# A change to a kernel

A Trainium2 kernel in raw Bass. Each change is traced through the code before it is run; then its result is given, and at the end why.

## The inputs

From the reference program:

~~~python
kernel_name = 'mk_decoder_postln_d1_seqx_r8_868f24'
~~~

The reference program's inputs, by name, type and shape:

~~~text
x: float32 [128, 64, 128]
ctx_1024: float32 [128, 64, 128]
L0_attn_q_proj: float32 [128, 128]
L0_attn_k_proj: float32 [128, 128]
L0_attn_v_proj: float32 [128, 128]
L0_attn_o_proj: float32 [128, 128]
L0_xattn_W_Q: float32 [16, 128, 8]
L0_xattn_W_K: float32 [16, 128, 8]
L0_xattn_W_V: float32 [16, 128, 8]
L0_xattn_g_w: float32 [128, 128]
L0_xattn_g_b: float32 [128]
L0_xattn_out_w: float32 [128, 128]
L0_xattn_out_b: float32 [128]
L0_ffn_expert_sel: float32 [32, 128]
L0_ffn_keys: float32 [32, 128, 64]
L0_ffn_values: float32 [32, 64, 128]
~~~

## The kernel

This version passes the check below. Parts that the changes do not touch are left out, as marked.

~~~python
import concourse.bass as bass
from concourse import mybir
from contextlib import ExitStack
def decoder_layer(nc: bass.Bass, x, ctx_in, q_proj, k_proj, v_proj, o_proj, W_Q, W_K, W_V, g_w, g_b,
                  out_w, out_b, expert_sel, keys, values, consts, out):
    f32, f32r = mybir.dt.float32, mybir.dt.float32r
    ALU = mybir.AluOpType
    ACT = mybir.ActivationFunctionType
    AX = mybir.AxisListType
    BATCH, S, D = x.shape
    H, _, HD = W_Q.shape
    E, _, F = keys.shape
    P = 128
    TOK = 512
    TILES = BATCH * S // TOK
    PAIRS = TOK // P
    SEQS = TOK // S
    QUADS = 4
    BLOCKS = E * F // P
    TOP = 4
    GATE_PARTS = (0, 2, 4, 8)
    MAX8 = 8
    SCALE = float(HD) ** -0.5
# ... lines 24 to 26 left out
    gate_rows = nc.dram_tensor("gate_rows", (E, TOK), f32, kind="Internal").ap()
    stack = ExitStack()
    with stack:
        def sb(name, shape, dtype=f32):
            return stack.enter_context(nc.sbuf_tensor(name, shape, dtype))
        def ps(name):
            return stack.enter_context(nc.psum_tensor(name, [P, 512], f32))
        def sem(name):
            return stack.enter_context(nc.semaphore(name))
        const = sb("const", [P, consts.shape[1]])
        col = [0]
        def part(n):
            col[0] += n
            return const[:, col[0] - n:col[0]]
        ident = part(P)
# ... lines 42 to 44 left out
        q_cos, q_sin, k_cos, k_sin = part(S), part(S), part(S), part(S)
# ... lines 46 to 50 left out
        wqT, wkT, wvT, woT, wgT, wouT, selT = (wT[:, n, :] for n in range(7))
        wq2, wk2, wv2 = sb("wq2", [P, P]), sb("wk2", [P, P]), sb("wv2", [P, P])
        wq2r, wk2r = sb("wq2r", [P, P]), sb("wk2r", [P, P])
# ... lines 54 to 71 left out
        x1_tok, x1T = sb("x1_tok", [P, PAIRS, D]), sb("x1T", [P, TOK])
        c_tok, cT = sb("c_tok", [P, PAIRS, D]), sb("cT", [P, TOK])
        x1b_tok = sb("x1b_tok", [P, PAIRS, D])
        k2c, k2s, q2c, q2s = sb("k2c", [P, TOK]), sb("k2s", [P, TOK]), sb("q2c", [P, TOK]), sb("q2s", [P, TOK])
# ... lines 76 to 82 left out
        x2_tok, x2T = sb("x2_tok", [P, PAIRS, D]), sb("x2T", [P, TOK])
        x2T_hi, x2T_lo = sb("x2T_hi", [P, TOK], f32r), sb("x2T_lo", [P, TOK], f32r)
        sel_e, sel_d = sb("sel_e", [P, PAIRS, E]), sb("sel_d", [P, PAIRS, E])
# ... lines 86 to 90 left out
        x2c_tok = sb("x2c_tok", [P, PAIRS, D])
        hidden = [sb(f"hidden{n}", [P, TOK]) for n in range(2)]
        yT, out_tok = sb("yT", [P, TOK]), sb("out_tok", [P, PAIRS, D])
        h_tok = [sb(f"h{n}_tok", [P, PAIRS, D]) for n in range(3)]
# ... lines 95 to 99 left out
        A = [ps("attn0"), ps("attn1")]
        R = [ps("ret0"), ps("ret1")]
        M = ps("third")
        HB = [ps("hid0"), ps("hid1")]
        Y = ps("expert_sum")
# ... lines 105 to 110 left out
        pe_xT, pe_k, pe_q, xT_set, kT_set, qT_set = (sem(n) for n in (
            "pe_xT", "pe_k", "pe_q", "xT_set", "kT_set", "qT_set"))
# ... lines 113 to 119 left out
        pe_cT, cT_set, x1b_set, pe_k2, k2_set, pe_q2, q2_set = (sem(n) for n in (
            "pe_cT", "cT_set", "x1b_set", "pe_k2", "k2_set", "pe_q2", "q2_set"))
        k2_mul, q2_mul, q2_exp_set, pe_v2, v2_set = (sem(n) for n in (
            "k2_mul", "q2_mul", "q2_exp_set", "pe_v2", "v2_set"))
# ... lines 124 to 129 left out
        pe_out, pe_x2T, x2T_set, pe_sel, sel_exp, sel_add, sel_inv = (sem(n) for n in (
            "pe_out", "pe_x2T", "x2T_set", "pe_sel", "sel_exp", "sel_add", "sel_inv"))
# ... lines 132 to 135 left out
        keys_split, x2T_split = sem("keys_split"), sem("x2T_split")
        x2c_set, pe_hid, hid_set, pe_y, yT_set, pe_ytok = (sem(n) for n in (
            "x2c_set", "pe_hid", "hid_set", "pe_y", "yT_set", "pe_ytok"))
        h_set = [sem(f"h{n}_set") for n in range(3)]
        st_set, mo_set = [sem(f"st{n}_set") for n in range(3)], [sem(f"mo{n}_set") for n in range(3)]
        ln_set, rs_set = [sem(f"ln{n}_set") for n in range(3)], [sem(f"rs{n}_set") for n in range(3)]
        x1_set, x2_set, out_set = sem("x1_set"), sem("x2_set"), sem("out_set")
        stored = sem("stored")
        block = stack.enter_context(nc.Block())
        def over_tiles(engine, turn):
            turn(0, None, None, None)
            turn(1, 0, None, None)
            turn(2, 1, 0, None)
            with engine.Fori(3, TILES) as i:
                turn(i, i - 1, i - 2, i - 3)
            turn(None, TILES - 1, TILES - 2, TILES - 3)
            turn(None, None, TILES - 1, TILES - 2)
            turn(None, None, None, TILES - 1)
        def after(engine, semaphore, value):
            if not isinstance(value, int) or value > 0:
                engine.wait_ge(semaphore, value)
        def wait_apart(engine, fixed, count, semaphore, value):
            engine.wait_ge(fixed, count)
            engine.wait_ge(semaphore, value)
        FILL = [("pair0", "scores", 0), ("pair0", "sims", 0), ("pair0", "ret", 0), ("pair0", "weighted", 2),
                ("pair1", "scores", 1), ("pair1", "sims", 1), ("pair1", "ret", 1), ("pair1", "weighted", 0),
                ("pair2", "scores", 1), ("pair2", "sims", 1), ("pair2", "ret", 1), ("pair2", "weighted", 1),
                ("pair3", "scores", 1), ("pair3", "sims", 1), ("pair3", "ret", 1), ("pair3", "weighted", 0),
                ("joint", "begin", 1), ("joint", "inverse", 1), ("joint", "project", 1), ("joint", "variance", 1)]
        assert sum(n for _, _, n in FILL) == BLOCKS
        def blocks_at(part_, step):
            at = 0
            for p_, s_, n in FILL:
                if (p_, s_) == (part_, step):
                    return range(at, at + n)
                at += n
        @block.sync
        def _(sp):
            sp.sem_inc(stored, 16)
            sp.dma_start(const[:, :], consts).then_inc(consts_in, 16)
            sp.dma_start(x_tok[:, :, :], x_tiles[0]).then_inc(x_in, 16)
            for n, w in enumerate((q_proj, k_proj, v_proj, o_proj, g_w, out_w)):
# ... lines 178 to 189 left out
            def turn(a, t, f, g, more_x=True, more_c=True):
# ... lines 191 to 193 left out
                if a is not None and more_x:
                    sp.wait_ge(pe_xT, a + 1)
                    sp.wait_ge(xr_set, a + 1)
                    sp.dma_start(x_tok[:, :, :], x_tiles[a + 1]).then_inc(x_in, 16)
                if f is not None:
                    sp.wait_ge(gatesT_set, f + 1)
                    sp.dma_start(gate_rows.rearrange("e (c p) -> c e p", c=PAIRS),
                                 gatesT[:, :]).then_inc(gates_out, 16)
                    sp.wait_ge(gates_out, 16 * f + 16)
                    rows = gate_rows.rearrange("(b two) t -> two b t", two=2)
                    for n, k in enumerate(GATE_PARTS):
                        end = (GATE_PARTS + (BLOCKS,))[n + 1]
                        for half in range(2):
                            sp.dma_start(gate_bc[F * half:F * half + F, k:end, :],
                                         rows[half:half + 1, k:end].broadcast_to([F, end - k, TOK])
                                         ).then_inc(gates_in[n], 16)
                if g is not None:
                    sp.wait_ge(out_set, 4 * g + 4)
                    sp.dma_start(out_tiles[g], out_tok[:, :, :]).then_inc(stored, 16)
            turn(0, None, None, None)
            turn(1, 0, None, None)
# ... lines 215 to 223 left out
        def _(pe):
# ... lines 225 to 229 left out
            def turned(dst, tok):
                for c in range(PAIRS):
                    last = tr(dst[:, c * P:(c + 1) * P], tok[:, c, :], ident)
                return last
            def token_values(src, w, dst):
                for c in range(PAIRS):
                    last = mm(dst[:, c * P:(c + 1) * P], src[:, c * P:(c + 1) * P], w, start=True, stop=True)
                return last
            def weighted_values(p, weights, dst):
                for b in range(2):
                    for e in range(2):
                        for q in range(QUADS):
                            last = mm(dst[32 * q:32 * q + 32, b * S:(b + 1) * S],
                                      v_pad[:, b, p * QUADS + q, 2 * e:2 * e + 2, :],
                                      weights(b, 2 * q + e), start=(e == 0), stop=(e == 1))
                return last
            def retained_values(p, dst):
                for q in range(2):
                    for head in range(4):
                        for half in range(2):
                            last = mm(dst[64 * half:64 * half + 64, q * S:(q + 1) * S],
                                      v2_pad[:, p, 2 * half + q, head * 64:head * 64 + 64],
                                      simT[half][:, (4 * q + head) * S:(4 * q + head + 1) * S],
                                      start=(head == 0), stop=(head == 3))
                return last
            def hidden_of(f, k):
                if k == 0:
                    pe.wait_ge(h_set[2], f + 1)
                    pe.wait_ge(x2T_split, 2 * f + 2)
                if k == 1:
                    pe.wait_ge(gatesT_set, f + 1)
                if k >= 2:
                    pe.wait_ge(hid_set, 16 * f + k - 1)
                hi, lo = keys_hi[:, k * P:(k + 1) * P], keys_lo[:, k * P:(k + 1) * P]
                mm(HB[k % 2][:, :], hi, x2T_hi[:, :], start=True, stop=False)
                mm(HB[k % 2][:, :], hi, x2T_lo[:, :], start=False, stop=False)
                mm(HB[k % 2][:, :], lo, x2T_hi[:, :], start=False, stop=True).then_inc(pe_hid, 1)
            def to_experts(f, k):
                if k >= 1:
                    hidden_of(f, k)
                    from_experts(f, k - 1)
            def from_experts(f, k):
                if k == 0:
                    pe.wait_ge(yT_set, f + 1)
                pe.wait_ge(hid_set, 16 * f + k + 1)
                mm(Y[:, :], vals_sb[:, k, :], hidden[k % 2][:, :],
                   start=(k == 0), stop=(k == BLOCKS - 1)).then_inc(pe_y, 1)
            def turn(a, t, f, g):
                def fill(part_, step):
                    tile = g if part_ == "joint" else f
                    if tile is not None:
                        for k in blocks_at(part_, step):
                            to_experts(tile, k)
# ... lines 283 to 289 left out
                if t is not None:
                    pe.wait_ge(attnT_set, t + 1)
                    pe.wait_ge(raw_set, 4 * t + 4)
                    for c in range(PAIRS):
                        last = mm(A[0][:, c * P:(c + 1) * P], attnT[:, c * P:(c + 1) * P], woT,
                                  start=True, stop=True)
                    last.then_inc(pe_o, 1)
                fill("joint", "project")
                if f is not None:
                    pe.wait_ge(sq_set, f + 1)
                    mm(R[1][:, :], head_mean, ret_sq[:, :], start=True, stop=True).then_inc(pe_var, 1)
                fill("joint", "variance")
                if a is not None:
                    pe.wait_ge(x_in, 16 * a + 16)
                    after(pe, h_set[0], a)
                    turned(A[0], x_tok).then_inc(pe_xT, 1)
                if g is not None:
                    from_experts(g, BLOCKS - 1)
                if t is not None:
                    pe.wait_ge(c_in, 16 * t + 16)
                    after(pe, ret_set, 4 * t)
                    turned(R[0], c_tok).then_inc(pe_cT, 1)
                if a is not None:
                    pe.wait_ge(xT_set, a + 1)
                    if f is not None:
                        pe.wait_ge(gate_set, f + 1)
                    mm(M[:, :], wqT, xT[:, :], start=True, stop=True).then_inc(pe_q, 1)
                    mm(A[0][:, :], wkT, xT[:, :], start=True, stop=True).then_inc(pe_k, 1)
                if t is not None:
                    pe.wait_ge(cT_set, t + 1)
                    mm(R[0][:, :], wk2[:, :], cT[:, :], start=True, stop=True).then_inc(pe_k2, 1)
                if f is not None:
                    pe.wait_ge(gvar_set, f + 1)
                    pe.wait_ge(gated_set, f + 1)
                    for c in range(PAIRS):
                        last = mm(R[1][:, c * P:(c + 1) * P], gated[:, c * P:(c + 1) * P], wouT,
                                  start=True, stop=True)
                    last.then_inc(pe_out, 1)
                if t is not None:
                    pe.wait_ge(x1_set, 4 * t + 4)
                    turned(A[1], x1_tok).then_inc(pe_x1T, 1)
                if g is not None:
                    pe.wait_ge(yT_set, g + 2)
                    for c in range(PAIRS):
                        last = tr(HB[0][:, c * P:(c + 1) * P], yT[:, c * P:(c + 1) * P], ident)
                    last.then_inc(pe_ytok, 1)
                if a is not None:
                    pe.wait_ge(kT_set, a + 1)
                    token_values(xT, wvT, A[0]).then_inc(pe_v, 1)
                if t is not None:
                    if f is not None:
                        pe.wait_ge(h_set[1], f + 1)
                    mm(R[1][:, :], wk2r[:, :], cT[:, :], start=True, stop=True).then_inc(pe_k2, 1)
                if t is not None:
                    pe.wait_ge(x1T_set, t + 1)
                    mm(Y[:, :], wq2r[:, :], x1T[:, :], start=True, stop=True)
                    if g is not None:
                        pe.wait_ge(h_set[2], g + 2)
                    mm(HB[0][:, :], wq2[:, :], x1T[:, :], start=True, stop=True).then_inc(pe_q2, 1)
                if f is not None:
                    pe.wait_ge(x2_set, 4 * f + 4)
                    turned(HB[1], x2_tok).then_inc(pe_x2T, 1)
                if t is not None:
                    pe.wait_ge(k2_mul, 2 * t + 1)
                    token_values(cT, wv2c[:, :], R[0]).then_inc(pe_v2, 1)
                if a is not None:
                    pe.wait_ge(v_set, 4 * a + 4)
                    pe.wait_ge(k_exp_set, 4 * a + 1)
                if f is not None:
                    pe.wait_ge(x2T_set, f + 1)
                    for c in range(PAIRS):
                        last = mm(HB[1][:, c * E:(c + 1) * E], x2T[:, c * P:(c + 1) * P], selT[:, 0:E],
                                  start=True, stop=True)
                    last.then_inc(pe_sel, 1)
                for p in range(PAIRS):
                    if a is not None:
                        if p == 0:
                            wait_apart(pe, w_rot, 4, qT_set, a + 1)
                        else:
                            wait_apart(pe, w_rot, 4, raw_set, 4 * a + p)
                        for b in range(2):
                            for half in range(2):
                                rows = slice(64 * half, 64 * half + 64)
                                last = mm(A[half][b * S:(b + 1) * S, :], qT[rows, (2 * p + b) * S:(2 * p + b + 1) * S],
                                          k_exp[rows, p % 2, :, b * S:(b + 1) * S], start=True, stop=True)
                        last.then_inc(pe_scores, 1)
                    if t is not None and p == 0:
                        if a is not None:
                            pe.wait_ge(qT_set, a + 1)
                        mm(M[:, :], wgT, x1T[:, :], start=True, stop=True).then_inc(pe_gate, 1)
                        pe.wait_ge(q2_exp_set, 4 * t + 1)
                        pe.wait_ge(v2_set, 2 * t + 2)
                        pe.wait_ge(k2_set, t + 1)
                    if f is not None and p == 0:
                        pe.wait_ge(gates_set, f + 1)
                        tr(HB[1][:, 0:P], gates[:, :, :], ident).then_inc(pe_gates, 1)
                    fill(f"pair{p}", "scores")
                    if t is not None:
                        if p > 0:
                            wait_apart(pe, w_rot, 4, ret_set, 4 * t + p)
                        for b in range(2):
                            for half in range(2):
                                rows = slice(64 * half, 64 * half + 64)
                                last = mm(R[half][b * S:(b + 1) * S, :], k2T[rows, (2 * p + b) * S:(2 * p + b + 1) * S],
                                          q2_exp[rows, p % 2, :, b * S:(b + 1) * S], start=True, stop=True)
                        last.then_inc(pe_sim, 1)
                    if f is not None and p == 0:
                        hidden_of(f, 0)
                    fill(f"pair{p}", "sims")
                    if a is not None:
                        for half in range(2):
                            pe.wait_ge(exp_set, 8 * a + 2 * p + half + 1)
                            for n in range(4):
                                last = tr(A[half][:, n * P:(n + 1) * P], probs[half][:, n * P:(n + 1) * P], ident)
                            last.then_inc(pe_probsT, 1)
                    if t is not None:
                        pe.wait_ge(decayed, 8 * t + 2 * p + 2)
                        retained_values(p, R[0]).then_inc(pe_ret, 1)
                    fill(f"pair{p}", "ret")
# ... lines 409 to 413 left out
                            pe.wait_ge(k_exp_set, 4 * a + p + 2)
                        weighted_values(p, lambda b, hp: probsT[hp // 4][
                            :, (hp % 4) * P + b * S:(hp % 4) * P + (b + 1) * S], A[0]).then_inc(pe_attn, 1)
                    fill(f"pair{p}", "weighted")
            pe.wait_ge(w_copied, 2)
            pe.wait_ge(w_rot, 4)
            pe.wait_ge(w_mean, 3)
# ... lines 421 to 425 left out
        def _(act):
# ... lines 427 to 439 left out
            def values_out():
                for h2 in range(2):
                    d = slice(HD * h2, HD * h2 + HD)
                    for b in range(2):
                        own = A[0][S * b:S * b + S, :].rearrange("p (n e d) -> p n e d", e=2, d=16)
                        run(v_pad[64 * h2:64 * h2 + 64, b, :, 0:4:3, d], own[:, :, :, d], ACT.Copy).then_inc(v_set, 1)
            def root(n, i):
                act.wait_ge(mo_set[n], 4 * i + 4)
                run(var_ln[n][:, :], moments[n][:, :, 1:2].rearrange("p c o -> p (c o)"), ACT.Ln,
                    bias=eps).then_inc(ln_set[n], 1)
                act.wait_ge(ln_set[n], i + 1)
                run(rstd[n][:, :], var_ln[n][:, :], ACT.Exp, scale=-0.5).then_inc(rs_set[n], 1)
            def turn(a, t, f, g):
# ... lines 453 to 457 left out
                if f is not None:
                    act.wait_ge(pe_var, f + 1)
                    run(grs[:, :], R[1][:, :], ACT.Ln, bias=eps).then_inc(gvar_set, 1)
                    act.wait_ge(gvar_set, f + 1)
                    run(grs[:, :], grs[:, :], ACT.Exp, scale=-0.5).then_inc(grs_set, 1)
                if a is not None:
                    act.wait_ge(pe_xT, a + 1)
                    run(xT[:, :], A[0][:, :], ACT.Copy).then_inc(xT_set, 1)
                if t is not None:
                    act.wait_ge(pe_cT, t + 1)
                    run(cT[:, :], R[0][:, :], ACT.Copy).then_inc(cT_set, 1)
                if g is not None:
                    act.wait_ge(pe_y, 16 * g + 16)
                    run(yT[:, :], Y[:, :], ACT.Copy).then_inc(yT_set, 1)
                if a is not None:
                    act.wait_ge(pe_k, a + 1)
                    run(kT[:, :], A[0][:, :], ACT.Copy).then_inc(kT_set, 1)
                    act.wait_ge(pe_q, a + 1)
                    run(qT[:, :], M[:, :], ACT.Copy).then_inc(qT_set, 1)
                if t is not None:
                    act.wait_ge(pe_x1T, t + 1)
                    run(x1T[:, :], A[1][:, :], ACT.Copy).then_inc(x1T_set, 1)
                if a is not None:
                    act.wait_ge(pe_v, a + 1)
                    values_out()
                if f is not None:
                    root(1, f)
                if f is not None:
                    act.wait_ge(pe_x2T, f + 1)
                    run(x2T[:, :], HB[1][:, :], ACT.Copy).then_inc(x2T_set, 1)
                    act.wait_ge(pe_sel, f + 1)
                    run(sel_e[:, :, :], HB[1][:, 0:PAIRS * E], ACT.Exp, scale=-1.0).then_inc(sel_exp, 1)
                if t is not None:
                    act.wait_ge(pe_v2, t + 1)
                    for b in range(2):
                        rows = slice(S * b, S * b + S)
                        own = v2_pad[rows, :, :, :].rearrange("p c n (h w) -> p (c n) h w", w=72)
                        run(own[:, :, :, 32 * b:32 * b + HD],
                            R[0][rows, :].rearrange("p (m h d) -> p m h d", h=4, d=HD), ACT.Copy).then_inc(v2_set, 1)
                if a is not None:
                    act.wait_ge(x_in, 16 * a + 16)
                    after(act, h_set[0], a)
                    run(xr_tok[:, :, :], x_tok[:, :, :], ACT.Copy).then_inc(xr_set, 1)
                if f is not None:
                    act.wait_ge(x2T_set, f + 1)
                    run(x2T_hi[:, :], x2T[:, :], ACT.Copy).then_inc(x2T_split, 1)
                if t is not None:
                    act.wait_ge(pe_gate, t + 1)
                    run(sw[:, :], M[:, :], ACT.Exp, scale=-1.0, bias=gb_neg[:, :]).then_inc(sw_exp, 1)
                if f is not None:
                    act.wait_ge(pe_gates, f + 1)
                    after(act, gates_out, 16 * f)
                    run(gatesT[:, :], HB[1][:, 0:P], ACT.Copy).then_inc(gatesT_set, 1)
                for p in range(PAIRS):
                    if a is not None:
                        for half in range(2):
                            act.wait_ge(shifted, 8 * a + 2 * p + half + 1)
                            run(probs[half][:, :], probs[half][:, :], ACT.Exp, scale=SCALE).then_inc(exp_set, 1)
                    if a is not None:
                        for half in range(2):
                            act.wait_ge(pe_probsT, 8 * a + 2 * p + half + 1)
                            run(probsT[half][:, :], A[half][:, :], ACT.Copy).then_inc(probsT_set, 1)
                    if t is not None and p == 0:
                        act.wait_ge(sw_exp, t + 1)
                        run(sw[:, :], sw[:, :], ACT.Ln, bias=one).then_inc(sw_log, 1)
                        act.wait_ge(sw_log, t + 1)
                        run(sw[:, :], sw[:, :], ACT.Exp, scale=-1.0).then_inc(sw_inv, 1)
                    if t is not None:
                        act.wait_ge(pe_ret, 4 * t + p + 1)
                        run(ret_sep[:, p * P:(p + 1) * P], R[0][:, 0:P], ACT.Copy).then_inc(ret_set, 1)
                    if a is not None:
                        act.wait_ge(pe_attn, 4 * a + p + 1)
# ... lines 530 to 534 left out
        def _(dve):
# ... lines 536 to 561 left out
            def norm_stats(n, i):
                for c in range(PAIRS):
                    v.bn_stats(stats[n][:, c, :], h_tok[n][:, c, :]).then_inc(st_set[n], 1)
                dve.wait_ge(st_set[n], 4 * i + 4)
                v.memset(spare[:, :], 0.0)
                for c in range(PAIRS):
                    v.bn_aggr(moments[n][:, c, :], stats[n][:, c, :]).then_inc(mo_set[n], 1)
            def norm_apply(n, i, dst, done):
                dve.wait_ge(mo_set[n], 4 * i + 4)
                dve.wait_ge(rs_set[n], i + 1)
                for c in range(PAIRS):
                    v.tensor_scalar(dst[:, c, :], h_tok[n][:, c, :], moments[n][:, c, 0:1], rstd[n][:, c:c + 1],
                                    ALU.subtract, ALU.mult).then_inc(done, 1)
            def gate_block(f, k):
                if k in GATE_PARTS:
                    dve.wait_ge(gates_in[GATE_PARTS.index(k)], 32 * f + 32)
                dve.wait_ge(pe_hid, 16 * f + k + 1)
                if k >= 2:
                    dve.wait_ge(pe_y, 16 * f + k - 1)
                v.scalar_tensor_tensor(out=hidden[k % 2][:, :], in0=HB[k % 2][:, :], scalar=0.0,
                                       in1=gate_bc[:, k, :], op0=ALU.max, op1=ALU.mult).then_inc(hid_set, 1)
            def over_seqs(ap):
                return ap.rearrange("p (a t) -> p a t", a=1).broadcast_to([P, SEQS, S])
            def seqs(ap):
                return ap.rearrange("p (a t) -> p a t", t=S)
            def toks(bank):
                return bank[:, :].rearrange("p (c d) -> p c d", c=PAIRS)
            def turn(a, t, f, g):
                def fill(part_, step):
                    tile = g if part_ == "joint" else f
                    if tile is not None:
                        for k in blocks_at(part_, step):
                            gate_block(tile, k)
# ... lines 595 to 613 left out
                if f is not None:
# ... lines 615 to 625 left out
                    dve.wait_ge(retT_set, 8 * f + 8)
                    v.tensor_tensor(gated[:, :], gated[:, :], gateT[:, :], ALU.mult).then_inc(gated_set, 1)
                if t is not None:
                    dve.wait_ge(pe_k2, 2 * t + 1)
                    after(dve, k2_set, t)
                    v.tensor_tensor(seqs(k2c[:, :]), seqs(R[0][:, :]), over_seqs(k_cos), ALU.mult).then_inc(k2_mul, 1)
                if f is not None:
                    dve.wait_ge(pe_out, f + 1)
                    dve.wait_ge(x1b_set, f + 1)
                    v.tensor_tensor(h_tok[1][:, :, :], toks(R[1]), x1b_tok[:, :, :], ALU.add).then_inc(h_set[1], 1)
                    dve.wait_ge(h_set[1], f + 1)
                    norm_stats(1, f)
                if g is not None:
                    dve.wait_ge(pe_ytok, g + 1)
                    dve.wait_ge(x2c_set, g + 1)
                    v.tensor_tensor(h_tok[2][:, :, :], toks(HB[0]), x2c_tok[:, :, :], ALU.add).then_inc(h_set[2], 1)
                if f is not None:
                    norm_apply(1, f, x2_tok, x2_set)
                if t is not None:
                    dve.wait_ge(pe_k2, 2 * t + 2)
                    v.tensor_tensor(seqs(k2s[:, :]), seqs(R[1][:, :]), over_seqs(k_sin), ALU.mult).then_inc(k2_mul, 1)
                    dve.wait_ge(pe_q2, t + 1)
                    v.tensor_tensor(seqs(q2c[:, :]), seqs(HB[0][:, :]), over_seqs(q_cos), ALU.mult).then_inc(q2_mul, 1)
                    v.tensor_tensor(seqs(q2s[:, :]), seqs(Y[:, :]), over_seqs(q_sin), ALU.mult).then_inc(q2_mul, 1)
                if f is not None:
                    dve.wait_ge(sel_exp, f + 1)
                    v.tensor_scalar(sel_d[:, :, :], sel_e[:, :, :], 1.0, None, ALU.add).then_inc(sel_add, 1)
                    dve.wait_ge(sel_add, f + 1)
                    v.reciprocal(sel_g[:, :, 0:E], sel_d[:, :, :]).then_inc(sel_inv, 1)
# ... lines 655 to 663 left out
                    dve.wait_ge(matched, 4 * f + 4)
                    v.tensor_tensor(gates[:, :, :], sel_g[:, :, 0:E], sel_m[:, :, 0:E],
                                    ALU.subtract).then_inc(gates_set, 1)
                for p in range(PAIRS):
                    if a is not None:
                        dve.wait_ge(pe_scores, 4 * a + p + 1)
                        for half in range(2):
                            n = 8 * a + 2 * p + half
                            after(dve, sum_set, n - 1)
                            v.tensor_tensor(seqs(probs[half][:, :]), seqs(A[half][:, :]), over_seqs(causal),
                                            ALU.add).then_inc(masked, 1)
                            dve.wait_ge(masked, n + 1)
                            v.tensor_reduce(row_max[:, half, :], seqs(probs[half][:, :]), axis=AX.X,
                                            op=ALU.max).then_inc(max_set, 1)
                    fill(f"pair{p}", "scores")
                    if t is not None:
                        dve.wait_ge(pe_sim, 4 * t + p + 1)
                        for half in range(2):
                            v.tensor_tensor(simT[half][:, :], R[half][:, :], decay[:, 8 * half * S:8 * (half + 1) * S],
                                            ALU.mult).then_inc(decayed, 1)
                    if g is not None and p == 0:
                        dve.wait_ge(h_set[2], g + 2)
                        norm_stats(2, g)
                    fill(f"pair{p}", "sims")
                    if a is not None:
                        for half in range(2):
                            dve.wait_ge(exp_set, 8 * a + 2 * p + half + 1)
                            v.tensor_reduce(row_sum[:, p, half, :], seqs(probs[half][:, :]), axis=AX.X,
                                            op=ALU.add).then_inc(sum_set, 1)
                    fill(f"pair{p}", "ret")
                    if a is not None and p == PAIRS - 1:
                        dve.wait_ge(sum_set, 8 * a + 8)
                        v.reciprocal(row_inv[:, :, :],
                                     row_sum[:, :, :, :].rearrange("p c g j -> p c (g j)")).then_inc(inv_set, 1)
                    fill(f"pair{p}", "weighted")
                    if t is not None and p == 0:
                        dve.wait_ge(sw_inv, t + 1)
                        v.scalar_tensor_tensor(out=gateT[:, :], in0=M[:, :], scalar=gb[:, :], in1=sw[:, :],
                                               op0=ALU.add, op1=ALU.mult).then_inc(gate_set, 1)
                    if g is not None and p == 0:
                        dve.wait_ge(stored, 16 * g + 16)
# ... lines 705 to 707 left out
        def _(pool):
# ... lines 709 to 713 left out
            def expand(src, p, dst, done):
                heads = src[:, p * P:(p + 1) * P].rearrange("p (a t) -> p a t", a=1).broadcast_to([P, 8, P])
                pick = head_pick.rearrange("p (a t) -> p a t", t=1).broadcast_to([P, 8, P])
                gp.tensor_tensor(dst[:, p % 2, :, :], heads, pick, ALU.mult).then_inc(done, 1)
            def turn(a, t, f, g):
# ... lines 719 to 733 left out
                for p in range(PAIRS):
                    if a is not None:
                        for half in range(2):
                            pool.wait_ge(max_set, 8 * a + 2 * p + half + 1)
                            top = row_max[:, half, :].rearrange("p (a o) -> p a o", o=1).broadcast_to([P, 8, S])
                            s = probs[half][:, :].rearrange("p (a t) -> p a t", t=S)
# ... lines 740 to 742 left out
                    if t is not None and p + 2 < PAIRS:
                        pool.wait_ge(pe_sim, 4 * t + p + 1)
                        expand(q2T, p + 2, q2_exp, q2_exp_set)
                    if a is not None and p + 2 < PAIRS:
                        expand(kT, p + 2, k_exp, k_exp_set)
                    if t is not None and p == 1:
                        pool.wait_ge(x1_set, 4 * t + 4)
                        if f is not None:
                            pool.wait_ge(x2_set, 4 * f + 4)
                        gp.tensor_tensor(x1b_tok[:, :, :], x1_tok[:, :, :],
                                         ob[:, :].rearrange("p (a d) -> p a d", a=1).broadcast_to([P, PAIRS, D]),
                                         ALU.add).then_inc(x1b_set, 1)
                    if f is not None and p == 1:
                        if t is None:
                            pool.wait_ge(x2_set, 4 * f + 4)
                        gp.tensor_copy(x2c_tok[:, :, :], x2_tok[:, :, :]).then_inc(x2c_set, 1)
                if a is not None:
                    wait_apart(pool, bias_in, 32, inv_set, a + 1)
# ... lines 761 to 764 left out
def constant_table():
    import numpy as np
    P, S, H, HD = 128, 64, 16, 8
# ... lines 768 to 776 left out
    scale = base[None, :] ** power[:, None]
# ... lines 778 to 786 left out
_INS = ["x", "ctx_1024", "L0_attn_q_proj", "L0_attn_k_proj", "L0_attn_v_proj", "L0_attn_o_proj",
        "L0_xattn_W_Q", "L0_xattn_W_K", "L0_xattn_W_V", "L0_xattn_g_w", "L0_xattn_g_b",
        "L0_xattn_out_w", "L0_xattn_out_b", "L0_ffn_expert_sel", "L0_ffn_keys", "L0_ffn_values"]
def kernel(**inputs):
# ... lines 791 to 797 left out
    for name, a in named:
        arrays[f"in_{name}"] = a
        args.append(nc.dram_tensor(f"in_{name}", a.shape, mybir.dt.from_np(a.dtype), kind="ExternalInput").ap())
    args.append(nc.dram_tensor("out_0", inputs["x"].shape, mybir.dt.float32, kind="ExternalOutput").ap())
# ... lines 802 to 805 left out
~~~

## The check

Each version is built for the chip and then run in the instruction-level simulator with its race detector on. The run must end, and the outputs must be finite and agree with the reference within bounds. A version can fail by a data race, a semaphore race, a deadlock, NaN or inf, wrong values, a read of memory that it has not written, or a refusal by the build. The simulator fills memory that was never written with NaN and refuses most reads of bytes that still belong to an earlier tile. The race detector takes semaphore waits and drains, with what follows from them, as order. Queue order serves between TensorE's matmuls and transposes, except in the row-tile case below; on another engine it does not order a compute instruction's write after an earlier compute instruction's read, whatever the distance. It also counts as data races, when nothing orders them, two engines on one PSUM bank and 32-partition quadrant, reads included; two matmuls from different row tiles of one tiling mode into one bank and quadrant; and two Pool instructions in which different Q7 cores both read or both write the same 16 partitions, the cores being counted from each operand's start partition. A wait on an engine's compute instruction covers its earlier compute instructions. Most reads of SBUF or PSUM bytes last written under another tensor's name are refused, padding included.

## Change 1, to the kernel above

~~~diff
--- before.py
+++ after.py
@@ -157,11 +157,11 @@
         def wait_apart(engine, fixed, count, semaphore, value):
             engine.wait_ge(fixed, count)
             engine.wait_ge(semaphore, value)
-        FILL = [("pair0", "scores", 0), ("pair0", "sims", 0), ("pair0", "ret", 0), ("pair0", "weighted", 2),
+        FILL = [("pair0", "scores", 0), ("pair0", "sims", 0), ("pair0", "ret", 0), ("pair0", "weighted", 1),
                 ("pair1", "scores", 1), ("pair1", "sims", 1), ("pair1", "ret", 1), ("pair1", "weighted", 0),
                 ("pair2", "scores", 1), ("pair2", "sims", 1), ("pair2", "ret", 1), ("pair2", "weighted", 1),
                 ("pair3", "scores", 1), ("pair3", "sims", 1), ("pair3", "ret", 1), ("pair3", "weighted", 0),
-                ("joint", "begin", 1), ("joint", "inverse", 1), ("joint", "project", 1), ("joint", "variance", 1)]
+                ("joint", "begin", 0), ("joint", "inverse", 1), ("joint", "project", 1), ("joint", "variance", 1), ("joint", "late", 1), ("joint", "after", 1)]
         assert sum(n for _, _, n in FILL) == BLOCKS
         def blocks_at(part_, step):
             at = 0
@@ -203,6 +203,8 @@
                     rows = gate_rows.rearrange("(b two) t -> two b t", two=2)
                     for n, k in enumerate(GATE_PARTS):
                         end = (GATE_PARTS + (BLOCKS,))[n + 1]
+                        if g is not None and n == len(GATE_PARTS) - 1:
+                            sp.wait_ge(yT_set, f + 1)
                         for half in range(2):
                             sp.dma_start(gate_bc[F * half:F * half + F, k:end, :],
                                          rows[half:half + 1, k:end].broadcast_to([F, end - k, TOK])
@@ -303,8 +305,6 @@
                     pe.wait_ge(x_in, 16 * a + 16)
                     after(pe, h_set[0], a)
                     turned(A[0], x_tok).then_inc(pe_xT, 1)
-                if g is not None:
-                    from_experts(g, BLOCKS - 1)
                 if t is not None:
                     pe.wait_ge(c_in, 16 * t + 16)
                     after(pe, ret_set, 4 * t)
@@ -328,11 +328,6 @@
                 if t is not None:
                     pe.wait_ge(x1_set, 4 * t + 4)
                     turned(A[1], x1_tok).then_inc(pe_x1T, 1)
-                if g is not None:
-                    pe.wait_ge(yT_set, g + 2)
-                    for c in range(PAIRS):
-                        last = tr(HB[0][:, c * P:(c + 1) * P], yT[:, c * P:(c + 1) * P], ident)
-                    last.then_inc(pe_ytok, 1)
                 if a is not None:
                     pe.wait_ge(kT_set, a + 1)
                     token_values(xT, wvT, A[0]).then_inc(pe_v, 1)
@@ -342,13 +337,16 @@
                     mm(R[1][:, :], wk2r[:, :], cT[:, :], start=True, stop=True).then_inc(pe_k2, 1)
                 if t is not None:
                     pe.wait_ge(x1T_set, t + 1)
-                    mm(Y[:, :], wq2r[:, :], x1T[:, :], start=True, stop=True)
-                    if g is not None:
-                        pe.wait_ge(h_set[2], g + 2)
-                    mm(HB[0][:, :], wq2[:, :], x1T[:, :], start=True, stop=True).then_inc(pe_q2, 1)
+                    if a is not None:
+                        pe.wait_ge(qT_set, a + 1)
+                    mm(M[:, :], wq2[:, :], x1T[:, :], start=True, stop=True).then_inc(pe_q2, 1)
+                fill("joint", "late")
                 if f is not None:
                     pe.wait_ge(x2_set, 4 * f + 4)
-                    turned(HB[1], x2_tok).then_inc(pe_x2T, 1)
+                    turned(A[1], x2_tok).then_inc(pe_x2T, 1)
+                if t is not None:
+                    pe.wait_ge(k2_mul, 2 * t + 2)
+                    mm(R[1][:, :], wq2r[:, :], x1T[:, :], start=True, stop=True).then_inc(pe_q2, 1)
                 if t is not None:
                     pe.wait_ge(k2_mul, 2 * t + 1)
                     token_values(cT, wv2c[:, :], R[0]).then_inc(pe_v2, 1)
@@ -358,13 +356,15 @@
                 if f is not None:
                     pe.wait_ge(x2T_set, f + 1)
                     for c in range(PAIRS):
-                        last = mm(HB[1][:, c * E:(c + 1) * E], x2T[:, c * P:(c + 1) * P], selT[:, 0:E],
+                        last = mm(A[1][:, c * E:(c + 1) * E], x2T[:, c * P:(c + 1) * P], selT[:, 0:E],
                                   start=True, stop=True)
                     last.then_inc(pe_sel, 1)
                 for p in range(PAIRS):
                     if a is not None:
                         if p == 0:
                             wait_apart(pe, w_rot, 4, qT_set, a + 1)
+                            if f is not None:
+                                pe.wait_ge(sel_exp, f + 1)
                         else:
                             wait_apart(pe, w_rot, 4, raw_set, 4 * a + p)
                         for b in range(2):
@@ -373,15 +373,19 @@
                                 last = mm(A[half][b * S:(b + 1) * S, :], qT[rows, (2 * p + b) * S:(2 * p + b + 1) * S],
                                           k_exp[rows, p % 2, :, b * S:(b + 1) * S], start=True, stop=True)
                         last.then_inc(pe_scores, 1)
+                    if g is not None and p == 0:
+                        for k in blocks_at("joint", "after"):
+                            to_experts(g, k)
                     if t is not None and p == 0:
-                        if a is not None:
-                            pe.wait_ge(qT_set, a + 1)
+                        pe.wait_ge(q2_mul, 2 * t + 2)
                         mm(M[:, :], wgT, x1T[:, :], start=True, stop=True).then_inc(pe_gate, 1)
                         pe.wait_ge(q2_exp_set, 4 * t + 1)
                         pe.wait_ge(v2_set, 2 * t + 2)
                         pe.wait_ge(k2_set, t + 1)
                     if f is not None and p == 0:
                         pe.wait_ge(gates_set, f + 1)
+                        if g is not None:
+                            pe.wait_ge(hid_set, 16 * g + 16)
                         tr(HB[1][:, 0:P], gates[:, :, :], ident).then_inc(pe_gates, 1)
                     fill(f"pair{p}", "scores")
                     if t is not None:
@@ -393,8 +397,8 @@
                                 last = mm(R[half][b * S:(b + 1) * S, :], k2T[rows, (2 * p + b) * S:(2 * p + b + 1) * S],
                                           q2_exp[rows, p % 2, :, b * S:(b + 1) * S], start=True, stop=True)
                         last.then_inc(pe_sim, 1)
-                    if f is not None and p == 0:
-                        hidden_of(f, 0)
+                    if g is not None and p == 0:
+                        from_experts(g, BLOCKS - 1)
                     fill(f"pair{p}", "sims")
                     if a is not None:
                         for half in range(2):
@@ -402,6 +406,11 @@
                             for n in range(4):
                                 last = tr(A[half][:, n * P:(n + 1) * P], probs[half][:, n * P:(n + 1) * P], ident)
                             last.then_inc(pe_probsT, 1)
+                    if g is not None and p == 0:
+                        pe.wait_ge(yT_set, g + 2)
+                        for c in range(PAIRS):
+                            last = tr(HB[0][:, c * P:(c + 1) * P], yT[:, c * P:(c + 1) * P], ident)
+                        last.then_inc(pe_ytok, 1)
                     if t is not None:
                         pe.wait_ge(decayed, 8 * t + 2 * p + 2)
                         retained_values(p, R[0]).then_inc(pe_ret, 1)
@@ -414,6 +423,8 @@
                             pe.wait_ge(k_exp_set, 4 * a + p + 2)
                         weighted_values(p, lambda b, hp: probsT[hp // 4][
                             :, (hp % 4) * P + b * S:(hp % 4) * P + (b + 1) * S], A[0]).then_inc(pe_attn, 1)
+                    if f is not None and p == 0:
+                        hidden_of(f, 0)
                     fill(f"pair{p}", "weighted")
             pe.wait_ge(w_copied, 2)
             pe.wait_ge(w_rot, 4)
@@ -466,9 +477,6 @@
                 if t is not None:
                     act.wait_ge(pe_cT, t + 1)
                     run(cT[:, :], R[0][:, :], ACT.Copy).then_inc(cT_set, 1)
-                if g is not None:
-                    act.wait_ge(pe_y, 16 * g + 16)
-                    run(yT[:, :], Y[:, :], ACT.Copy).then_inc(yT_set, 1)
                 if a is not None:
                     act.wait_ge(pe_k, a + 1)
                     run(kT[:, :], A[0][:, :], ACT.Copy).then_inc(kT_set, 1)
@@ -484,9 +492,9 @@
                     root(1, f)
                 if f is not None:
                     act.wait_ge(pe_x2T, f + 1)
-                    run(x2T[:, :], HB[1][:, :], ACT.Copy).then_inc(x2T_set, 1)
+                    run(x2T[:, :], A[1][:, :], ACT.Copy).then_inc(x2T_set, 1)
                     act.wait_ge(pe_sel, f + 1)
-                    run(sel_e[:, :, :], HB[1][:, 0:PAIRS * E], ACT.Exp, scale=-1.0).then_inc(sel_exp, 1)
+                    run(sel_e[:, :, :], A[1][:, 0:PAIRS * E], ACT.Exp, scale=-1.0).then_inc(sel_exp, 1)
                 if t is not None:
                     act.wait_ge(pe_v2, t + 1)
                     for b in range(2):
@@ -498,9 +506,6 @@
                     act.wait_ge(x_in, 16 * a + 16)
                     after(act, h_set[0], a)
                     run(xr_tok[:, :, :], x_tok[:, :, :], ACT.Copy).then_inc(xr_set, 1)
-                if f is not None:
-                    act.wait_ge(x2T_set, f + 1)
-                    run(x2T_hi[:, :], x2T[:, :], ACT.Copy).then_inc(x2T_split, 1)
                 if t is not None:
                     act.wait_ge(pe_gate, t + 1)
                     run(sw[:, :], M[:, :], ACT.Exp, scale=-1.0, bias=gb_neg[:, :]).then_inc(sw_exp, 1)
@@ -508,11 +513,19 @@
                     act.wait_ge(pe_gates, f + 1)
                     after(act, gates_out, 16 * f)
                     run(gatesT[:, :], HB[1][:, 0:P], ACT.Copy).then_inc(gatesT_set, 1)
+                if f is not None:
+                    act.wait_ge(x2T_set, f + 1)
+                    if g is not None:
+                        act.wait_ge(pe_hid, 16 * g + 16)
+                    run(x2T_hi[:, :], x2T[:, :], ACT.Copy).then_inc(x2T_split, 1)
                 for p in range(PAIRS):
                     if a is not None:
                         for half in range(2):
                             act.wait_ge(shifted, 8 * a + 2 * p + half + 1)
                             run(probs[half][:, :], probs[half][:, :], ACT.Exp, scale=SCALE).then_inc(exp_set, 1)
+                    if g is not None and p == 0:
+                        act.wait_ge(pe_y, 16 * g + 16)
+                        run(yT[:, :], Y[:, :], ACT.Copy).then_inc(yT_set, 1)
                     if a is not None:
                         for half in range(2):
                             act.wait_ge(pe_probsT, 8 * a + 2 * p + half + 1)
@@ -635,18 +648,19 @@
                     v.tensor_tensor(h_tok[1][:, :, :], toks(R[1]), x1b_tok[:, :, :], ALU.add).then_inc(h_set[1], 1)
                     dve.wait_ge(h_set[1], f + 1)
                     norm_stats(1, f)
-                if g is not None:
-                    dve.wait_ge(pe_ytok, g + 1)
-                    dve.wait_ge(x2c_set, g + 1)
-                    v.tensor_tensor(h_tok[2][:, :, :], toks(HB[0]), x2c_tok[:, :, :], ALU.add).then_inc(h_set[2], 1)
                 if f is not None:
                     norm_apply(1, f, x2_tok, x2_set)
                 if t is not None:
                     dve.wait_ge(pe_k2, 2 * t + 2)
                     v.tensor_tensor(seqs(k2s[:, :]), seqs(R[1][:, :]), over_seqs(k_sin), ALU.mult).then_inc(k2_mul, 1)
-                    dve.wait_ge(pe_q2, t + 1)
-                    v.tensor_tensor(seqs(q2c[:, :]), seqs(HB[0][:, :]), over_seqs(q_cos), ALU.mult).then_inc(q2_mul, 1)
-                    v.tensor_tensor(seqs(q2s[:, :]), seqs(Y[:, :]), over_seqs(q_sin), ALU.mult).then_inc(q2_mul, 1)
+                    dve.wait_ge(pe_q2, 2 * t + 1)
+                    v.tensor_tensor(seqs(q2c[:, :]), seqs(M[:, :]), over_seqs(q_cos), ALU.mult).then_inc(q2_mul, 1)
+                if g is not None:
+                    for k in blocks_at("joint", "late"):
+                        gate_block(g, k)
+                if t is not None:
+                    dve.wait_ge(pe_q2, 2 * t + 2)
+                    v.tensor_tensor(seqs(q2s[:, :]), seqs(R[1][:, :]), over_seqs(q_sin), ALU.mult).then_inc(q2_mul, 1)
                 if f is not None:
                     dve.wait_ge(sel_exp, f + 1)
                     v.tensor_scalar(sel_d[:, :, :], sel_e[:, :, :], 1.0, None, ALU.add).then_inc(sel_add, 1)
@@ -664,6 +678,9 @@
                     dve.wait_ge(matched, 4 * f + 4)
                     v.tensor_tensor(gates[:, :, :], sel_g[:, :, 0:E], sel_m[:, :, 0:E],
                                     ALU.subtract).then_inc(gates_set, 1)
+                if g is not None:
+                    for k in blocks_at("joint", "after"):
+                        gate_block(g, k)
                 for p in range(PAIRS):
                     if a is not None:
                         dve.wait_ge(pe_scores, 4 * a + p + 1)
@@ -681,15 +698,18 @@
                         for half in range(2):
                             v.tensor_tensor(simT[half][:, :], R[half][:, :], decay[:, 8 * half * S:8 * (half + 1) * S],
                                             ALU.mult).then_inc(decayed, 1)
-                    if g is not None and p == 0:
-                        dve.wait_ge(h_set[2], g + 2)
-                        norm_stats(2, g)
                     fill(f"pair{p}", "sims")
                     if a is not None:
                         for half in range(2):
                             dve.wait_ge(exp_set, 8 * a + 2 * p + half + 1)
                             v.tensor_reduce(row_sum[:, p, half, :], seqs(probs[half][:, :]), axis=AX.X,
                                             op=ALU.add).then_inc(sum_set, 1)
+                    if g is not None and p == 0:
+                        dve.wait_ge(pe_ytok, g + 1)
+                        dve.wait_ge(x2c_set, g + 1)
+                        v.tensor_tensor(h_tok[2][:, :, :], toks(HB[0]), x2c_tok[:, :, :], ALU.add).then_inc(h_set[2], 1)
+                        dve.wait_ge(h_set[2], g + 2)
+                        norm_stats(2, g)
                     fill(f"pair{p}", "ret")
                     if a is not None and p == PAIRS - 1:
                         dve.wait_ge(sum_set, 8 * a + 8)
~~~

### Trace

1. The diff in order.
- FILL: counts change, adding ("joint","late") and ("joint","after").
- SP: the last `gate_bc` part waits for `yT_set`.
- PE: `from_experts(g, 15)` and the `yT` transposes (`HB[0]`) move into pair 0. The q2 matmuls go to `M` and `R[1]`, with two `pe_q2` increments.
- PE: late block; x2 transposes and selector go to `A[1]`; scores wait for `sel_exp`; after block; new waits before `wgT` and the gates transpose; `hidden_of(f, 0)` moves later.
- ACT: the `yT` copy moves into pair 0; x2T and sel_e read `A[1]`; `x2T_hi` moves later and waits for `pe_hid`.
- DVE: q2c reads `M`, q2s reads `R[1]`; late and after gate blocks are added; the `h_tok[2]` add moves into pair 0, and both it and its stats now stand after the row sums.

2. FILL sum: 1 + 3 + 4 + 3 + (0+1+1+1+1+1) = 16 = BLOCKS. Block 0 is pair0; 1-3 pair1; 4-7 pair2; 8-10 pair3; 11, 12, 13 inverse, project, variance; 14 late; 15 after. The assert holds. PE and DVE both run 14 and 15 for `g` before block 0 of `f`, so `pe_hid` goes 16g+15, 16g+16, then 16f+1 = 16g+17.

3. Is part 3 of `gate_bc` (k 8..15) overwritten while g's blocks 14 and 15 need it? `sp.wait_ge(yT_set, f + 1)` stands before it. `pe.wait_ge(yT_set, g + 2)` shows an initial 1, so f+1 = g+2 is tile g's copy, after all 16 blocks. Parts 0 to 2 cover k 0..7, read in the previous turn. f=0 has no predecessor. Closed.

4. `HB` banks. Block 14 uses `HB[0]` after `hid_set` 16g+13; block 15 uses `HB[1]` after 16g+14. The gates transpose into `HB[1]` waits for `hid_set` 16g+16, so DVE has read block 15. The `yT` transposes enter `HB[0]` after PE has seen 16g+16. `hidden_of(f, 0)` waits for `h_set[2]` f+1 = g+2, the moved add. `hidden_of(f, 1)` waits for `gatesT_set`. All close.

5. `hidden[0]` for block 0 of f has no `pe_y` wait. DVE waits for `pe_hid` 16f+1, and that matmul follows `from_experts(g, 14)` and `(g, 15)` on TensorE. The Trainium skill states that matmuls complete in program order. Closed. `Y` is now used only by the experts; block 0's start waits for `yT_set` f+1.

6. `M`: with `a`, wq2 waits for `qT_set`. In turn(None, T-1, T-2, T-3) that wait is absent; is DVE's read of `M` for gateT of tile f finished? PE has already waited for `gated_set` f+1, and that DVE multiply reads gateT, so it follows the gateT write in `M`'s reader. ACT's read for `sw` precedes `sw_inv`, which DVE waited for. wgT then waits for `q2_mul` 2t+2, past q2c. Closed.

7. `R[1]`: wk2r, then k2s makes `k2_mul` 2t+2, then wq2r, then q2s makes `q2_mul` 2t+2, which PE awaits before pair 0 sims. `pe_q2` increments are matched as 2t+1 and 2t+2. Closed on the printed lines.

8. `A[1]`: x2 transposes follow `x1T_set` t+1. With t None (f=T-1), the previous reader is ACT's sel_e of T-2; DVE waited for that `sel_exp` before the later `x2_set` that PE awaits. Scores wait for `sel_exp` f+1. Selector matmuls wait for `x2T_set`. Closed. `x2T_hi` waits for `pe_hid` 16g+16. The `x2T_lo` writer lies in omitted lines and is not judged.

9. Cycles? In a middle turn a=3, t=2, f=1, g=0: DVE does k2s, q2c, gate 14 (`pe_hid` 15), q2s, selector, gate 15 (`pe_hid` 16), then masks. PE issues late, x2, wq2r, v2, sel, scores, block 15, gate, gates, sims, block 15 values, probsT, yT transposes. ACT does x2T, sel_e, v2, sw, gatesT, x2T_hi, exp, yT, probsT. Each wait points to something earlier in that chain. No printed cycle appears.

10. The moved add also reads `x2c_tok`: `dve.wait_ge(x2c_set, g + 1)`, then `toks(HB[0]), x2c_tok`. The writer is Pool, at p == 1: `gp.tensor_copy(x2c_tok[:, :, :], x2_tok[:, :, :])` for tile f. What now keeps Pool's write for f behind DVE's read for g? Before the change the add stood before `norm_apply(1, f, x2_tok, x2_set)`, so `pool.wait_ge(x2_set, 4 * f + 4)` covered it. After it, the add comes after `x2_set`, within pair 0.

11. Turns with `a`, for example a=3, g=0: Pool at p=1 first waits for `max_set` 8·3+2+0+1 = 27. DVE makes that in pair 1, after the pair 0 add. Ordered.

12. Turn(None, T-1, T-2, T-3): Pool at p=1 waits for `pe_sim` 4t+2. PE issues those matmuls after `hidden_of(f, 0)`, which waited for `h_set[2]` f+1, the add. Ordered.

13. Turn(None, None, T-1, T-2): a and t are None, f = T-1, g = T-2. In the pair loop Pool has neither `max_set` nor `pe_sim`; the only printed wait at p=1 is `if t is None: pool.wait_ge(x2_set, 4 * f + 4)`, value 4T. DVE reaches 4T in norm_apply(1, T-1). It then goes through the selector chain, gates_set, gate 15, and waits for `pe_ytok` T-1, which needs block 15's values, ACT's copy and PE's transposes. Only then does it read `x2c_tok` of tile T-2. Nothing printed makes Pool wait for `h_set[2]` or for anything after the add.

14. Could Pool's omitted preamble close it? Lines 719 to 733 are unseen and unchanged. If Pool makes `x2T_lo` there, it would follow `x2T_split` 2f+1, which ACT gives after `pe_hid` 16g+16. That does not include the yT copy, the transposes or the add. So this natural wait would not help. The copy could even land T-1's rows under T-2's sum, giving wrong values too, but the unordered access is itself a failure under the detector.

15. Other moved reads: `yT` is rewritten after `pe_y` 16g+16, past older PE transposes. The `h_tok[2]` stats stay on DVE behind `h_set[2]` g+2. `gate_rows` is rewritten behind `gatesT_set`, itself behind the DVE gates that follow gate 8's wait on part 3. These close.

16. Forecast: the bank and expert rearrangement holds. The draining turn with only f and g leaves Pool's write of `x2c_tok` unordered with DVE's read of the previous tile. A data race is expected there on every schedule, ahead of any comparison of values.

Verdict before the run: it fails with a data race (chance of passing: 7 in 100).

### Result

The version failed with a data race.

~~~text
RaceCondition: Single-core race (core 0)
WRITE(x2_tok) without proper synchronization with prior op READ(x2_tok) which is Pool instruction #357, but this WRITE is only synchronized with Pool instructions through #356.
Prior Instruction I-3721 :  PL TensorCopy out=[dt.float32@x2c_tok_set:[[512, 128], [1, 512]]] in=[dt.float32@x2_tok_set:[[512, 128], [1, 512]]]  update:S[x2c_set]++1
Current Instruction I-3383 : DVE TensorScalarPtr wait:S[rs1_set]>=16 out=[dt.float32@x2_tok_set:[[512, 128], [1, 128]]] in=[dt.float32@h1_tok_set:[[512, 128], [1, 128]], dt.float32@moments1_set:[[8, 128], [1, 1]], dt.float32@rstd1_set:[[4, 128], [1, 1]]] op0=AluOpType.subtract reverse0=False op1=AluOpType.mult reverse1=False apply_transpose=False is_tensor_scalar_addr=False is_scalar_tensor_tensor=False is_tensor_tensor_scan=False negate_second_output=False  update:S[x2_set]++1
~~~

## Trying a fix

The write is DVE's `norm_apply(1, f, x2_tok, x2_set)`: `rs1_set` >= 16 gives f = 15. The prior read, Pool #357, copies `x2_tok` to `x2c_tok` for tile 14. Pool #356 is likely that turn's `x1b_tok` add, covered by `x1b_set`. The change moved `dve.wait_ge(x2c_set, g + 1)` behind `norm_apply`. With `a` and `t` None, no printed wait before it covers the copy. Needed: `x2c_set` g+1 = 15 before the write, at its old place relative to `norm_apply`; the moved add stays. The same move opened the reverse hazard of steps 10 and 13: Pool's next copy can overwrite `x2c_tok` before the tile-14 add reads it. Pool needs `h_set[2]` f+1 = g+2 when `t` is None; steps 11 and 12 order the other turns.

~~~diff
--- before.py
+++ after.py
@@ -650,4 +650,6 @@
                     norm_stats(1, f)
                 if f is not None:
+                    if g is not None:
+                        dve.wait_ge(x2c_set, g + 1)
                     norm_apply(1, f, x2_tok, x2_set)
                 if t is not None:
@@ -776,4 +778,5 @@
                         if t is None:
                             pool.wait_ge(x2_set, 4 * f + 4)
+                            pool.wait_ge(h_set[2], f + 1)
                         gp.tensor_copy(x2c_tok[:, :, :], x2_tok[:, :, :]).then_inc(x2c_set, 1)
                 if a is not None:
~~~

DVE now waits for the previous turn's Pool copy before rewriting `x2_tok`, and Pool waits for the add before rewriting `x2c_tok`. Neither closes a cycle: the first copy is one turn old, and the tile-14 add needs only `x2c_set` 15 and PE and ACT work that, on the printed lines, does not need Pool's tile-15 copy. The remaining risk is a second hidden race around the moved work or the left-out Pool and ACT lines. Chance of passing: 77 in 100.

The patched version passed the check.

The pass confirms both waits together, not on a chip; neither hunk ran alone, so the Pool wait is not proven necessary. The patch cures the fault and keeps the rearrangement; it gives up overlap of Pool's tile-15 copy with the tile-14 add. The forecast's "needs only `x2c_set` 15 and PE and ACT work" is false: `pe.wait_ge(hid_set, 16 * f + k + 1)` also needs DVE's gate blocks, and those SP's `gate_bc` loads. That f = 15 falls in the turn with `a` and `t` None needs `TILES` to be 16, which the printed `BATCH * S // TOK` and the shape of `x` give.

## Why change 1 failed

The rule comes from the message and the check: a write must be ordered after an earlier read on another engine. Before the change the wait in front of the `h_tok[2]` add stood ahead of `norm_apply` and protected `x2_tok`. A chip is exposed too: the Trainium skill's architecture page calls unsynchronised access by independent engines a real hazard. Whether the bytes would actually be spoilt is not run.

The trace in hindsight. The outcome was reached by a neighbouring race, not the reported pair. Step 13 found Pool's `x2c_tok` write unordered with DVE's read in turn(None, None, T-1, T-2). The patched version adds `pool.wait_ge(h_set[2], f + 1)` where `t` is None, which closes exactly that; no run shows it failing alone.

Step 10 saw that the add had stood before `norm_apply`, but followed only `x2c_tok`; the `x2c_set` wait that moved with it also protected `x2_tok`, and no step asked about that. Steps 8 and 14 touched left-out lines, step 14 with a guess about `x2T_lo`. The pass reports no bank conflict or deadlock in the simulator, which supports steps 4 to 9.

To carry over. When an instruction is moved together with its waits, list every buffer those waits protected for the instructions it used to precede, reads by the signalling engine included, and check the draining turns, where other chains vanish.
